# Reordering of the per-turn schedule on ScalarE, VectorE and TensorE in the four-layer graph kernel

A Trainium2 kernel in raw Bass, reviewed for correctness before it was run.

## The reference

~~~python
import numpy as np
import jax
import jax.numpy as jnp
def _softmax(x, axis=-1):
    return jax.nn.softmax(x, axis=axis)
def _gelu(x):
    return jax.nn.gelu(x, approximate=True)
def _silu(x):
    return jax.nn.silu(x)
def _sigmoid(x):
    return jax.nn.sigmoid(x)
def _layernorm(x, axis=-1, eps=1e-05):
    m = jnp.mean(x, axis=axis, keepdims=True)
    v = jnp.var(x, axis=axis, keepdims=True)
    return (x - m) / jnp.sqrt(v + eps)
def _scatter_add(tgt, idx, src, axis=0):
    return tgt.at[idx].add(src)
def _segment_sum(src, seg, n):
    return jax.ops.segment_sum(src, seg, n)
kernel_name = 'mk_adj_preln_d4_adj_r2_2029e1'
def setup_inputs(seed: int=0):
    np.random.seed(seed)
    _w = jnp.asarray
    def _rec_inputs():
        import jax
        import jax.numpy as jnp
        _gk = jax.random.key(seed)
        x = -0.0002928 + 1 * jax.random.normal(jax.random.fold_in(_gk, 1), (128, 128, 256), jnp.float32)
        _a = jax.random.bernoulli(jax.random.fold_in(_gk, 2), 0.0625, (128, 128, 128))
        _a = jnp.logical_or(_a, jnp.swapaxes(_a, -1, -2))
        _a = jnp.logical_or(_a, jnp.eye(128, dtype=bool))
        _af = _a.astype(jnp.float32)
        _af = _af * jax.random.uniform(jax.random.fold_in(_gk, 3), (128, 128, 128), jnp.float32, 0.05, 1)
        adj = _af
        _nm = jnp.ones((128, 128), dtype=bool)
        nodemask = _nm
        return (x, adj, nodemask)
    x, adj, nodemask = _rec_inputs()
    def _L0_gnn_setup():
        import jax, jax.numpy as jnp
        import numpy as np
        B, N, DIN, DOUT, K = (4, 1024, 256, 256, 3)
        key = jax.random.key(seed)
        ks = jax.random.split(key, 8)
        X = jax.random.normal(ks[0], (B, N, DIN), dtype=jnp.float32)
        A = jax.random.uniform(ks[1], (B, N, N), dtype=jnp.float32)
        Wv = jax.random.normal(ks[2], (DIN, DOUT), dtype=jnp.float32) * 0.02
        bv = jax.random.normal(ks[3], (DOUT,), dtype=jnp.float32) * 0.02
        aw = jax.random.normal(ks[4], (2 * DOUT, 1), dtype=jnp.float32) * 0.05
        ab = jax.random.normal(ks[5], (1,), dtype=jnp.float32) * 0.05
        Wk = jax.random.normal(ks[6], (K, DIN, DOUT), dtype=jnp.float32) * 0.02
        bk = jax.random.normal(ks[7], (K, DOUT), dtype=jnp.float32) * 0.02
        return {'X': X, 'A': A, 'Wv': Wv, 'bv': bv, 'aw': aw, 'ab': ab, 'Wk': Wk, 'bk': bk}
    _L0_gnn_all = _L0_gnn_setup()
    _L0_gnn_in = {k: v for k, v in _L0_gnn_all.items() if k in ('Wv', 'bv', 'aw', 'ab', 'Wk', 'bk')}
    del _L0_gnn_all
    def _L1_gnn_setup():
        import jax, jax.numpy as jnp
        import numpy as np
        IN_F = 256
        OUT_F = 256
        ALPHA = 0.2
        NEG_INF = -9000000000000000.0
        key = jax.random.key(seed)
        k1, k2, k3, k4 = jax.random.split(key, 4)
        B, S = (8, 1024)
        hidden_state = jax.random.normal(k1, (B, S, IN_F), dtype=jnp.float32)
        adjacent_matrix = jax.random.uniform(k2, (B, S, S), dtype=jnp.float32)
        bound = 1.0 / np.sqrt(IN_F)
        W = jax.random.uniform(k3, (IN_F, OUT_F), dtype=jnp.float32, minval=-bound, maxval=bound)
        a_bound = 1.414 * np.sqrt(6.0 / (2 * OUT_F + 1))
        a = jax.random.uniform(k4, (2 * OUT_F, 1), dtype=jnp.float32, minval=-a_bound, maxval=a_bound)
        return {'hidden_state': hidden_state, 'adjacent_matrix': adjacent_matrix, 'W': W, 'a': a}
    _L1_gnn_all = _L1_gnn_setup()
    _L1_gnn_in = {k: v for k, v in _L1_gnn_all.items() if k in ('W', 'a')}
    del _L1_gnn_all
    def _L2_gnn_setup():
        import jax, jax.numpy as jnp
        import numpy as np
        B, N, F_IN, F_HID, F_OUT = (32, 512, 256, 256, 256)
        def _gcn_layer(x, adj, W, b):
            support = jnp.einsum('bnf,fh->bnh', x, W)
            return jnp.einsum('bnm,bmh->bnh', adj, support) + b
        key = jax.random.key(seed)
        ks = jax.random.split(key, 8)
        def xavier(k, fan_in, fan_out):
            bound = float(np.sqrt(6.0 / (fan_in + fan_out)))
            return jax.random.uniform(k, (fan_in, fan_out), jnp.float32, -bound, bound)
        return {'batch_graph': jax.random.normal(ks[0], (B, N, F_IN), jnp.float32), 'adj': jax.random.uniform(ks[1], (B, N, N), jnp.float32), 'W1': xavier(ks[2], F_IN, F_HID), 'b1': jnp.zeros((F_HID,), jnp.float32), 'W2': xavier(ks[3], F_HID, F_HID), 'b2': jnp.zeros((F_HID,), jnp.float32), 'W3': xavier(ks[4], F_HID, F_OUT), 'b3': jnp.zeros((F_OUT,), jnp.float32)}
    _L2_gnn_all = _L2_gnn_setup()
    _L2_gnn_in = {k: v for k, v in _L2_gnn_all.items() if k in ('W1', 'b1', 'W2', 'b2', 'W3', 'b3')}
    del _L2_gnn_all
    def _L3_gnn_setup():
        import jax, jax.numpy as jnp
        import numpy as np
        HEADS = 8
        DIM_HEAD = 64
        LA = 0.33
        LD = 0.33
        LG = 0.33
        key = jax.random.key(seed)
        ks = jax.random.split(key, 6)
        B, N, D = (4, 512, 256)
        inner = HEADS * DIM_HEAD
        x = jax.random.normal(ks[0], (B, N, D), jnp.float32)
        mask = jax.random.uniform(ks[1], (B, N)) < 0.9
        adjacency_mat = (jax.random.uniform(ks[2], (B, N, N)) < 0.05).astype(jnp.float32)
        distance_mat = jax.random.uniform(ks[3], (B, N, N), jnp.float32) * 5.0
        W_qkv = jax.random.normal(ks[4], (D, inner * 3), jnp.float32) * 0.02
        W_out = jax.random.normal(ks[5], (inner, D), jnp.float32) * 0.02
        b_out = jnp.zeros((D,), jnp.float32)
        return {'x': x, 'mask': mask, 'adjacency_mat': adjacency_mat, 'distance_mat': distance_mat, 'W_qkv': W_qkv, 'W_out': W_out, 'b_out': b_out}
    _L3_gnn_all = _L3_gnn_setup()
    _L3_gnn_in = {k: v for k, v in _L3_gnn_all.items() if k in ('W_qkv', 'W_out', 'b_out')}
    del _L3_gnn_all
    return {'x': x, 'adj': adj, 'nodemask': nodemask, 'L0_gnn_Wv': _L0_gnn_in['Wv'], 'L0_gnn_bv': _L0_gnn_in['bv'], 'L0_gnn_aw': _L0_gnn_in['aw'], 'L0_gnn_ab': _L0_gnn_in['ab'], 'L0_gnn_Wk': _L0_gnn_in['Wk'], 'L0_gnn_bk': _L0_gnn_in['bk'], 'L1_gnn_W': _L1_gnn_in['W'], 'L1_gnn_a': _L1_gnn_in['a'], 'L2_gnn_W1': _L2_gnn_in['W1'], 'L2_gnn_b1': _L2_gnn_in['b1'], 'L2_gnn_W2': _L2_gnn_in['W2'], 'L2_gnn_b2': _L2_gnn_in['b2'], 'L2_gnn_W3': _L2_gnn_in['W3'], 'L2_gnn_b3': _L2_gnn_in['b3'], 'L3_gnn_W_qkv': _L3_gnn_in['W_qkv'], 'L3_gnn_W_out': _L3_gnn_in['W_out'], 'L3_gnn_b_out': _L3_gnn_in['b_out']}
def reference(x, adj, nodemask, L0_gnn_Wv, L0_gnn_bv, L0_gnn_aw, L0_gnn_ab, L0_gnn_Wk, L0_gnn_bk, L1_gnn_W, L1_gnn_a, L2_gnn_W1, L2_gnn_b1, L2_gnn_W2, L2_gnn_b2, L2_gnn_W3, L2_gnn_b3, L3_gnn_W_qkv, L3_gnn_W_out, L3_gnn_b_out):
    import jax
    import jax.numpy as jnp
    def _L0_gnn_ref(X, A, Wv, bv, aw, ab, Wk, bk):
        import jax, jax.numpy as jnp
        import numpy as np
        B, N, DIN, DOUT, K = (4, 1024, 256, 256, 3)
        d = Wv.shape[1]
        Xw = X @ Wv + bv
        sj = Xw @ aw[:d, 0]
        si = Xw @ aw[d:, 0]
        e = jax.nn.leaky_relu(sj[:, None, :] + si[:, :, None] + ab[0], negative_slope=0.2)
        alpha_matrix = A * jnp.exp(e)
        transition = alpha_matrix / (jnp.sum(alpha_matrix, axis=-1, keepdims=True) + 1e-12)
        H = jnp.zeros(X.shape[:-1] + (d,), dtype=X.dtype)
        Xk = X
        for k in range(Wk.shape[0]):
            H = H + Xk @ Wk[k] + bk[k]
            Xk = jnp.einsum('bij,bjd->bid', transition, Xk)
        return jax.nn.relu(H)
    def _L1_gnn_ref(hidden_state, adjacent_matrix, W, a):
        import jax, jax.numpy as jnp
        import numpy as np
        IN_F = 256
        OUT_F = 256
        ALPHA = 0.2
        NEG_INF = -9000000000000000.0
        Wh = jnp.einsum('bsi,io->bso', hidden_state, W)
        Wh1 = Wh @ a[:OUT_F, :]
        Wh2 = Wh @ a[OUT_F:, :]
        e = Wh1 + jnp.swapaxes(Wh2, 1, 2)
        e = jax.nn.leaky_relu(e, negative_slope=ALPHA)
        attention = jnp.where(adjacent_matrix > 0.5, e, NEG_INF)
        attention = jax.nn.softmax(attention, axis=1)
        h_prime = jnp.einsum('bst,bto->bso', attention, Wh)
        return jax.nn.elu(h_prime)
    def _L2_gnn_ref(batch_graph, adj, W1, b1, W2, b2, W3, b3):
        import jax, jax.numpy as jnp
        import numpy as np
        B, N, F_IN, F_HID, F_OUT = (32, 512, 256, 256, 256)
        def _gcn_layer(x, adj, W, b):
            support = jnp.einsum('bnf,fh->bnh', x, W)
            return jnp.einsum('bnm,bmh->bnh', adj, support) + b
        x = jax.nn.relu(_gcn_layer(batch_graph, adj, W1, b1))
        x = jax.nn.relu(_gcn_layer(x, adj, W2, b2))
        out = _gcn_layer(x, adj, W3, b3)
        return out
    def _L3_gnn_ref(x, mask, adjacency_mat, distance_mat, W_qkv, W_out, b_out):
        import jax, jax.numpy as jnp
        import numpy as np
        HEADS = 8
        DIM_HEAD = 64
        LA = 0.33
        LD = 0.33
        LG = 0.33
        B, N, _ = x.shape
        scale = DIM_HEAD ** (-0.5)
        qkv = (x @ W_qkv).reshape(B, N, HEADS, 3, DIM_HEAD)
        q, k, v = (jnp.transpose(qkv[..., i, :], (0, 2, 1, 3)) for i in range(3))
        dots = jnp.einsum('bhid,bhjd->bhij', q, k) * scale
        big = jnp.finfo(dots.dtype).max
        m2 = mask[:, None, :, None] & mask[:, None, None, :]
        dots = jnp.where(m2, dots, -big)
        attn = jax.nn.softmax(dots, axis=-1) * LA
        adj = jnp.where(m2, adjacency_mat[:, None], 0.0)
        dist = jnp.where(m2, distance_mat[:, None], big)
        attn = attn + LG * adj + LD * jnp.exp(-dist)
        out = jnp.einsum('bhij,bhjd->bhid', attn, v)
        out = jnp.transpose(out, (0, 2, 1, 3)).reshape(B, N, HEADS * DIM_HEAD)
        return out @ W_out + b_out
    h = jnp.maximum(_layernorm(x, axis=-1), 0.0)
    x = x + _L0_gnn_ref(h, adj, L0_gnn_Wv, L0_gnn_bv, L0_gnn_aw, L0_gnn_ab, L0_gnn_Wk, L0_gnn_bk)
    h = jnp.maximum(_layernorm(x, axis=-1), 0.0)
    x = x + _L1_gnn_ref(h, adj, L1_gnn_W, L1_gnn_a)
    h = jnp.maximum(_layernorm(x, axis=-1), 0.0)
    x = x + _L2_gnn_ref(h, adj, L2_gnn_W1, L2_gnn_b1, L2_gnn_W2, L2_gnn_b2, L2_gnn_W3, L2_gnn_b3)
    h = jnp.maximum(_layernorm(x, axis=-1), 0.0)
    x = x + _L3_gnn_ref(h, nodemask, adj, adj, L3_gnn_W_qkv, L3_gnn_W_out, L3_gnn_b_out)
    return x
_drawn_inputs = setup_inputs
def setup_inputs(seed=0):
    import zlib
    import numpy as np
    out = dict(_drawn_inputs(seed))
    spreads = {'L2_gnn_b1': (0.0, 0.31),
     'L2_gnn_b2': (0.0, 0.8),
     'L2_gnn_b3': (0.0, 2.0),
     'L3_gnn_b_out': (0.0, 2.0)}
    factors = {'L0_gnn_Wv': 8.0, 'L0_gnn_bv': 64.0, 'L0_gnn_aw': 8.0, 'L1_gnn_a': 6.524}
    for name, (base, spread) in spreads.items():
        noise = np.random.default_rng([zlib.crc32(name.encode()), seed]).standard_normal(out[name].shape)
        drawn = base * np.exp(spread * noise) if base else spread * noise
        out[name] = jnp.asarray(drawn.astype(out[name].dtype))
    for name, factor in factors.items():
        out[name] = (out[name] * factor).astype(out[name].dtype)
    return out
~~~

## The kernel before

This version passed the check below.

Parts that the change does not touch are left out, as marked.

~~~python
import concourse.bass as bass
from concourse import mybir
from contextlib import ExitStack
def build(nc, x, adj, nodemask, l0_wv, l0_bv, l0_aw, l0_ab, l0_wk, l0_bk, l1_w, l1_a,
          l2_w1, l2_b1, l2_w2, l2_b2, l2_w3, l2_b3, l3_wqkv, l3_wout, l3_bout, out):
    fp32 = mybir.dt.float32
    f32r = mybir.dt.float32r
    bf16 = mybir.dt.bfloat16
    ALU = mybir.AluOpType
    ACT = mybir.ActivationFunctionType
    AX = mybir.AxisListType
    GRAPHS, N, D = x.shape
    P = 128
    C = D // P
    G = 2
    PAIRS = GRAPHS // G
    HEADS = 8
    DH = l3_wout.shape[0] // HEADS
    INNER = HEADS * DH
    HP = HEADS // 2
    KHOPS = l0_wk.shape[0]
    EXT = D + 2
    EPS = 1e-5
    ROW_EPS = 1e-12
    SLOPE = 0.2
    NEG_INF = -9e15
    CAP = 3e38
    BIG = 2.0 ** 127
    SCALE = float(DH) ** -0.5
    LA = LG = 0.33
    ctx = ExitStack()
    with ctx:
        def sb(name, shape, dt=fp32):
            return ctx.enter_context(nc.sbuf_tensor(name, shape, dt))
# ... lines 35 to 155 left out
        f = ctx.enter_context(nc.psum_tensor("f", [P, 4, 512], fp32))
        s_banks = ctx.enter_context(nc.psum_tensor("s_banks", [P, 4, 512], fp32))
        HALF = HEADS // 2
        BANKS = (2, 3, 0, 1)
# ... lines 160 to 168 left out
        sem = {n: ctx.enter_context(nc.semaphore(n)) for n in names}
        for k in range(4):
            for n in ("stats", "mv", "veps", "rstd", "hn", "dots", "nm", "pr", "ri", "pn", "PT", "at"):
                sem[f"{n}{k}"] = ctx.enter_context(nc.semaphore(f"{n}_{k}"))
# ... lines 173 to 313 left out
        def _(act):
# ... lines 315 to 345 left out
            def f_att1(n):
# ... lines 347 to 350 left out
                p.then_inc(sem["p1"], 1)
            def f_scaled(n):
                act.wait_ge(sem["rden1"], n)
                for g in range(G):
                    w = act.activation(whs[:, g, :], f[:, 2 + g, 0:D], ACT.Copy, scale=rden1[:, g:g + 1])
                w.then_inc(sem["whs"], 1)
            def f_elu(n):
                act.wait_ge(sem["mn"], n)
                act.activation(ex[:, :, :], mn[:, :, :], ACT.Exp).then_inc(sem["ex"], 1)
            def f_zt(n):
                act.wait_ge(sem["ZT"], n)
                copy(zt_hi[:, :, :], f[:, 1, :]).then_inc(sem["zt_hi"], 1)
            def f_exp_adj(n):
                act.wait_ge(sem["adjs"], n)
                act.activation(ed[:, :, :], adjs[:, :, :], ACT.Exp, scale=-1.0).then_inc(sem["ed"], 1)
            def s_relu(made, bank, bias, done, n):
                act.wait_ge(sem[made], n)
                for tile, name in ((y_hi, f"{done}_hi"), (y, done)):
                    for c in range(C):
                        r = act.activation(tile[:, c, :], bank[:, c * G * N:(c + 1) * G * N], ACT.Relu, bias=bias[:, c:c + 1])
                    r.then_inc(sem[name], 1)
            def s_sup(made, bank, done, n):
                act.wait_ge(sem[made], n)
                copy(sup[:, :, :], s_banks[:, bank, :]).then_inc(sem[done], 1)
            def s_h3(n):
                act.wait_ge(sem["T_h3"], n)
                for c in range(C):
                    act.activation(h3_hi[:, c, :, :], s_banks[:, 2, c * G * N:(c + 1) * G * N], ACT.Relu)\
                        .then_inc(sem["h3_hi"], 1)
            def s_q(n):
                act.wait_ge(sem["Q"], n)
                act.activation(qT[:, :, :, :], s_banks[:, 0:2, :], ACT.Copy, scale=SCALE).then_inc(sem["q"], 1)
            def s_k_even(n):
                act.wait_ge(sem["K"], n)
                copy(kbd[0:DH, :, :, 0, :], s_banks[0:DH, 2:4, :].rearrange("p b (q n) -> p (b q) n", n=N))\
                    .then_inc(sem["k_even"], 1)
            def s_v(n):
                act.wait_ge(sem["V"], n)
                copy(v[:, :, :], s_banks[:, 0:2, :]).then_inc(sem["v"], 1)
            def s_exps(q, n):
                act.wait_ge(sem[f"nm{q}"], n)
                for i in range(HALF):
                    e = act.activation(half(pr, q)[:, i, :], s_banks[:, BANKS[q], i * N:(i + 1) * N], ACT.Exp,
                                       bias=half(nm, q)[:, i:i + 1], accum_out=half(rs, q)[:, i:i + 1])
                e.then_inc(sem[f"pr{q}"], 1)
            def s_ot(g, n):
                act.wait_ge(sem[f"PV{g}"], n)
                copy(ot_hi[:, g, :, :], s_banks[:, BANKS[2 * g], :]).then_inc(sem[f"ot{g}_hi"], 1)
            def turn(f0, f1, s):
                if s is not None:
                    s_sup("SA", 2, "supa", s)
                if f0 is not None:
                    f_h0(f0, f1)
                    f_x_copy(f0, f1)
                if s is not None:
                    s_relu("Y2", s_banks[:, 3, :], gb2, "y2", s)
                if f0 is not None:
                    f_s2(f0)
                if s is not None:
                    s_sup("SB", 1, "supb", s)
                if f1 is not None:
                    f_h1(f1)
                if f0 is not None:
                    f_exp0(f0)
                if f1 is not None:
                    f_exp_adj(f1)
                if s is not None:
                    s_h3(s)
                if f1 is not None:
                    f_att1(f1)
                if s is not None:
                    s_q(s)
                if f0 is not None:
                    f_adj(f0, f1)
                if f1 is not None:
                    f_scaled(f1)
                if s is not None:
                    s_k_even(s)
                if f1 is not None:
                    f_elu(f1)
                if s is not None:
                    s_v(s)
                if f0 is not None:
                    f_trT(f0)
                if s is not None:
                    for q in range(4):
                        s_exps(q, s)
                if f1 is not None:
                    f_zt(f1)
                if s is not None:
                    s_ot(0, s)
                if f1 is not None:
                    s_relu("Y1", f[:, 3, :], gb1, "y1", f1)
                if f0 is not None:
                    f_s1(f0)
                if s is not None:
                    s_ot(1, s)
            act.wait_ge(sem["w_in3"], 16 * 8)
            turn(1, None, None)
            turn(2, 1, None)
            with act.Fori(1, PAIRS - 1) as t:
                turn(t + 2, t + 1, t)
            turn(None, PAIRS, PAIRS - 1)
            turn(None, None, PAIRS)
        @block.vector
        def _(dve):
            dve.wait_ge(sem["w_in"], 16 * (LOADS1 - 3))
            wl1 = w_raw[:, :, 3 * D:4 * D]
            k = 0
            for c in range(C):
                for j in range(2):
                    dve.tensor_tensor_reduce(out=junk[:, k, :], in0=wv_raw[:, c, :], in1=aw_bc[:, j, :], scale=1.0,
                                             scalar=0.0, op0=ALU.mult, op1=ALU.add, accum_out=att0[:, c, j:j + 1])
                    dve.tensor_tensor_reduce(out=junk[:, k + 1, :], in0=wl1[:, c, :], in1=a_bc[:, j, :], scale=1.0,
                                             scalar=0.0, op0=ALU.mult, op1=ALU.add, accum_out=att1[:, c, j:j + 1])
                    k += 2
            for j in range(2):
                last = dve.tensor_tensor_reduce(out=junk[:, k + j, :], in0=bv_bc[:, :], in1=aw_bc[:, j, :], scale=1.0,
                                                scalar=0.0, op0=ALU.mult, op1=ALU.add, accum_out=c_part[:, j:j + 1])
            last.then_inc(sem["w_att"], 1)
            dve.wait_ge(sem["w_att"], 1)
            dve.tensor_tensor(c_part[:, 2:3], c_part[:, 0:1], c_part[:, 1:2], ALU.add).then_inc(sem["w_c"], 1)
            dve.tensor_tensor(bsum_a[:, :], bk_bc[:, 0, :], bk_bc[:, 1, :], ALU.add).then_inc(sem["w_bsa"], 1)
            dve.wait_ge(sem["w_c"], 1)
            dve.tensor_tensor(c0[:, :], c_part[:, 2:3], ab_bc[:, :], ALU.add).then_inc(sem["w_c0"], 1)
            dve.wait_ge(sem["w_bsa"], 1)
            dve.tensor_tensor(bsum[:, :], bsum_a[:, :], bk_bc[:, 2, :], ALU.add)
            zero_col = [(k_hi, k_lo), (w1_hi, w1_lo)]
            for hi, lo in zero_col:
                for w in (hi, lo):
                    tail = w[:, :, :, D + 1:EXT] if w in (k_hi, k_lo) else w[:, :, D + 1:EXT]
                    last = dve.memset(tail.bitcast(fp32), 0.0)
            last.then_inc(sem["pad2_set"], 1)
            def hi_part(hi, full):
                return dve.tensor_copy(hi, full)
            def lo_part(lo, full, hi):
                return dve.tensor_tensor(lo, full, hi.bitcast(fp32), ALU.subtract)
            cols0 = [(k_hi[:, :, j, 0:D], k_lo[:, :, j, 0:D], w_raw[:, :, j * D:(j + 1) * D]) for j in range(KHOPS)]
            cols1 = [(k_hi[:, :, j, D:D + 1], k_lo[:, :, j, D:D + 1], att0[:, :, 1:2]) for j in range(KHOPS)]
            cols2 = [(w1_hi[:, :, 0:D], w1_lo[:, :, 0:D], wl1), (w1_hi[:, :, D:D + 1], w1_lo[:, :, D:D + 1], att1[:, :, 1:2])]
            cols3 = [(v0_hi[:, :, :], v0_lo[:, :, :], att0[:, :, 0:1].broadcast_to([P, C, P])),
                     (v1_hi[:, :, :], v1_lo[:, :, :], att1[:, :, 0:1].broadcast_to([P, C, P]))]
# ... lines 493 to 580 left out
            def f_cap(n):
                dve.wait_ge(sem["adjT"], n)
                dve.tensor_scalar(cap[:, :, :], adj_ji[:, :, :], 0.5, CAP, ALU.is_gt, ALU.mult).then_inc(sem["cap"], 1)
            def f_logits1(n):
                dve.wait_ge(sem["Wh"], n)
                dve.tensor_copy(wh2[:, :], f[:, 2:4, D]).then_inc(sem["wh2"], 1)
# ... lines 587 to 627 left out
                                  ALU.mult).then_inc(sem["bT"], 1)
            def s_x3(n):
                dve.wait_ge(sem["x2b"], n)
                for g in range(G):
                    dve.wait_ge(sem["OUT"], n * G - (G - 1 - g))
                    dve.tensor_tensor(x3[:, g, :], s_banks[:, g, 0:D], x2b[:, g, :], ALU.add)\
                        .then_inc(sem["x3"], 1)
            def s_k_odd(n):
                dve.wait_ge(sem["K"], n)
                dve.tensor_copy(kbd[DH:P, :, :, 1, :], s_banks[DH:P, 2:4, :].rearrange("p b (q n) -> p (b q) n", n=N))\
                    .then_inc(sem["k_odd"], 1)
            def s_max(q, n):
                dve.wait_ge(sem[f"dots{q}"], n)
                dve.tensor_reduce(half(nm, q), s_banks[:, BANKS[q], :].rearrange("p (h n) -> p h n", n=N),
                                  AX.X, ALU.max, negate=True).then_inc(sem[f"nm{q}"], 1)
            def s_rsum(q, n):
                dve.wait_ge(sem[f"pr{q}"], n)
                dve.reciprocal(half(ri, q), half(rs, q)).then_inc(sem[f"ri{q}"], 1)
            def s_at(q, n):
                dve.wait_ge(sem[f"PT{q}"], n)
                dve.tensor_tensor(half(at, q), s_banks[:, BANKS[q], :].rearrange("p (h n) -> p h n", n=N),
                                  bT[:, q // 2, :].unsqueeze(1).broadcast_to([P, HALF, N]), ALU.add).then_inc(sem[f"at{q}"], 1)
            def s_y_lo(layer, n):
                dve.wait_ge(sem[f"y{layer}"], n)
                dve.tensor_tensor(y_lo[:, :, :], y[:, :, :], y_hi[:, :, :].bitcast(fp32), ALU.subtract)\
                    .then_inc(sem[f"y{layer}_lo"], 1)
            def f_zt_lo(n):
                dve.wait_ge(sem["zt_hi"], n)
                dve.tensor_tensor(zt_lo[:, :, :].rearrange("p c n -> p (c n)"), f[:, 1, :],
                                  zt_hi[:, :, :].bitcast(fp32).rearrange("p c n -> p (c n)"), ALU.subtract)\
                    .then_inc(sem["zt_lo"], 1)
            def s_ot_lo(g, n):
                dve.wait_ge(sem[f"ot{g}_hi"], n)
                dve.tensor_tensor(ot_lo[:, g, :, :].rearrange("p h n -> p (h n)"), s_banks[:, BANKS[2 * g], :],
                                  ot_hi[:, g, :, :].bitcast(fp32).rearrange("p h n -> p (h n)"), ALU.subtract)\
                    .then_inc(sem[f"ot{g}_lo"], 1)
            def s_x4(n):
                dve.wait_ge(sem["W"], n)
                dve.wait_ge(sem["x3b"], n)
                dve.wait_ge(sem["out_done"], 16 * n)
                dve.scalar_tensor_tensor(x4[:, :, :], s_banks[:, 1, :].rearrange("p (g d) -> p g d", g=G), LA, x3b[:, :, :],
                                         ALU.mult, ALU.add).then_inc(sem["x4"], 1)
            def turn(fn, f0, f1, s, so):
                if f1 is not None:
                    dve.wait_ge(sem["x1"], f1)
                    norm_stats(1, x1, f1)
                if s is not None:
                    s_bT(s)
                if f0 is not None:
                    lo_relu(0, f[:, 0, :], h0_hi, h0_lo, f0)
                if f1 is not None:
                    norm_apply(1, x1, f1)
                if so is not None:
                    s_x4(so)
                if s is not None:
                    s_y_lo(2, s)
                if f0 is not None:
                    f_si(f0)
                    f_logits0(f0)
                if s is not None:
                    s_x3(s)
                    norm_stats(3, x3, s, sem["x3"])
                if f1 is not None:
                    lo_relu(1, s_banks[:, 2, :], h1_hi, h1_lo, f1)
                if s is not None:
                    norm_apply(3, x3, s)
                if f1 is not None:
                    f_logits1(f1)
                if s is not None:
                    lo_relu(3, s_banks[:, 2, :], h3_hi, h3_lo, s)
                if f1 is not None:
                    f_maxima1(f1)
                if f0 is not None:
                    f_transition(f0)
                if f1 is not None:
                    f_rden(f1)
                if f0 is not None:
                    f_cap(f0)
                if s is not None:
                    s_k_odd(s)
                if f1 is not None:
                    f_x2(f1)
                    f_x2_sum(f1)
                    dve.wait_ge(sem["x2"], f1)
                    norm_stats(2, x2, f1)
                if s is not None:
                    s_max(0, s)
                    s_max(1, s)
                if f1 is not None:
                    norm_apply(2, x2, f1)
                if s is not None:
                    s_rsum(0, s)
                if f1 is not None:
                    f_h2(f1)
                if s is not None:
                    s_max(2, s)
                    s_rsum(1, s)
                    s_max(3, s)
                    s_at(0, s)
                    s_rsum(2, s)
                    s_at(1, s)
                    s_rsum(3, s)
                if f1 is not None:
                    f_zt_lo(f1)
                if s is not None:
                    s_at(2, s)
                    s_ot_lo(0, s)
                    s_at(3, s)
                if fn is not None:
                    f_norm0(fn)
                if f1 is not None:
                    f_mask(f1)
                if fn is not None:
                    norm_apply(0, x0, fn)
                if f1 is not None:
                    s_y_lo(1, f1)
                if s is not None:
                    s_ot_lo(1, s)
                if f0 is not None:
                    f_x1(f0)
            turn(1, None, None, None, None)
            turn(2, 1, None, None, None)
            turn(3, 2, 1, None, None)
            turn(4, 3, 2, 1, None)
            with dve.Fori(2, PAIRS - 2) as t:
                turn(t + 3, t + 2, t + 1, t, t - 1)
            turn(None, PAIRS, PAIRS - 1, PAIRS - 2, PAIRS - 3)
            turn(None, None, PAIRS, PAIRS - 1, PAIRS - 2)
            turn(None, None, None, PAIRS, PAIRS - 1)
            turn(None, None, None, None, PAIRS)
        @block.tensor
        def _(pe):
            def mm(o, lhsT, rhs, start=True, stop=True, **kw):
                return pe.matmul(o, lhsT, rhs, start=start, stop=stop, **kw)
            def chunks3(o, pairs, start=True, stop=True, **kw):
                for i, (lh, ll, rh, rl) in enumerate(pairs):
                    mm(o, ll, rh, start=start and i == 0, stop=False, **kw)
                    mm(o, lh, rl, start=False, stop=False, **kw)
                    last = mm(o, lh, rh, start=False, stop=stop and i == len(pairs) - 1, **kw)
                return last
            def transposes(bank, k, n):
                for g in range(G):
                    pe.wait_ge(sem[f"hn{k}"], n * G - (G - 1 - g))
                    for c in range(C):
                        o = (c * G + g) * N
                        tile = hn[k]
                        last = pe.transpose(bank[:, o:o + N], tile[:, g, c * P:(c + 1) * P], ident[:, :])
                return last
            def hi_first(banks, by_chunk=None):
                for c in range(C):
                    if by_chunk is not None:
                        by_chunk(c)
                    for bank in banks:
                        for r, (o, early, _) in enumerate(bank):
                            for i in range(2):
                                mm(o, *early[c * 2 + i], start=(c == 0 and r == 0 and i == 0), stop=False,
                                   skip_group_check=True)
            def lo_last(banks):
                for bank in banks:
                    for o, _, late in bank:
                        for a, b in late:
                            last = mm(o, a, b, start=False, skip_group_check=True)
                return last
            def as_moving(o, w_hi, w_lo, h_hi, h_lo):
                early = [(w(c), h_hi[:, c, :, :]) for c in range(C) for w in (w_lo, w_hi)]
                return o, early, [(w_hi(c), h_lo[:, c, :, :]) for c in range(C)]
            def as_stationary(o, g, h_hi, h_lo, w_hi, w_lo):
                early = [(h_hi[:, c, g, :], w(c)) for c in range(C) for w in (w_lo, w_hi)]
                return o, early, [(h_lo[:, c, g, :], w_hi(c)) for c in range(C)]
            def by_node(hi, lo, g, w_hi, w_lo):
                return [(hi[:, c, g, :], lo[:, c, g, :], w_hi(c), w_lo(c)) for c in range(C)]
            def f_transpose_h(n, f1):
                if f1 is not None:
                    pe.wait_ge(sem["s1"], f1)
                transposes(f[:, 0, :], 0, n).then_inc(sem["T_h0"], 1)
            def f_transpose_adj(n, f1):
                pe.wait_ge(sem["adj_in"], 16 * n)
                if f1 is not None:
                    pe.wait_ge(sem["z1"], f1)
                for g in range(G):
                    last = pe.transpose(f[:, 1, g * N:(g + 1) * N], adj_ij[:, g, :], ident[:, :])
                last.then_inc(sem["T_adj"], 1)
            def f_logits0(n):
                pe.wait_ge(sem["h0_lo"], n)
                chunks3(s_banks[:, 3, 0:G * N], [(v0_hi[:, c, :], v0_lo[:, c, :], h0_hi[:, c, :, :], h0_lo[:, c, :, :])
                                           for c in range(C)]).then_inc(sem["E0"], 1)
            def f_hop2(n, f1):
                pe.wait_ge(sem["h0_lo"], n)
                if f1 is not None:
                    pe.wait_ge(sem["xt"], f1)
                for g in range(G):
                    last = chunks3(f[:, 2 + g, 0:EXT], by_node(h0_hi, h0_lo, g, lambda c: k_hi[:, c, 2, :],
                                                               lambda c: k_lo[:, c, 2, :]))
                last.then_inc(sem["S2p"], 1)
            def f_hop1(n, f1):
                pe.wait_ge(sem["h0_lo"], n)
                for g in range(G):
                    chunks3(f[:, 0, g * D:(g + 1) * D], by_node(h0_hi, h0_lo, g, lambda c: k_hi[:, c, 1, 0:D],
                                                                lambda c: k_lo[:, c, 1, 0:D]),
                            start=(g == 0), stop=False, skip_group_check=True)
            def f_trT(n):
                pe.wait_ge(sem["tr"], n)
                pe.wait_ge(sem["adjT"], n)
                for g in range(G):
                    last = pe.transpose(f[:, 1, g * N:(g + 1) * N], tr[:, g, :], ident[:, :])
                last.then_inc(sem["TT"], 1)
            def f_aggregate(bank, src, made, done, n):
                pe.wait_ge(sem["trT"], n)
                pe.wait_ge(sem[made], n)
                for g in range(G):
                    last = mm(f[:, bank, g * D:(g + 1) * D], trT[:, g, :], src[:, g, 0:D], start=False,
                              skip_group_check=True)
                last.then_inc(sem[done], 1)
            def f_hop0(n, s):
                if s is not None:
                    pe.wait_ge(sem["rx"], s)
                for g in range(G):
                    chunks3(f[:, 2, g * D:(g + 1) * D], by_node(h0_hi, h0_lo, g, lambda c: k_hi[:, c, 0, 0:D],
                                                                lambda c: k_lo[:, c, 0, 0:D]),
                            start=(g == 0), stop=False, skip_group_check=True)
            def f_transpose1(n, f0):
                transposes(s_banks[:, 2, :], 1, n).then_inc(sem["T_h1"], 1)
            def f_products1(n, f0, s):
                pe.wait_ge(sem["h1_hi"], n)
                logits = [[as_moving(f[:, 1, 0:G * N], lambda c: v1_hi[:, c, :], lambda c: v1_lo[:, c, :], h1_hi, h1_lo)]]
                wh = [[as_stationary(f[:, 2 + g, 0:EXT], g, h1_hi, h1_lo, lambda c: w1_hi[:, c, :], lambda c: w1_lo[:, c, :])]
                      for g in range(G)]
                if s is not None:
                    pe.wait_ge(sem["bT"], s)
                hi_first(logits)
                if f0 is not None:
                    pe.wait_ge(sem["s2"], f0)
                hi_first(wh)
                pe.wait_ge(sem["h1_lo"], n)
                lo_last(logits)
                lo_last(wh).then_inc(sem["Wh"], 1)
            def f_attend1(n):
                pe.wait_ge(sem["whs"], n)
                for g in range(G):
                    last = mm(f[:, 2, g * D:(g + 1) * D], p1[:, g, :], whs[:, g, :])
                last.then_inc(sem["Hp"], 1)
            def f_aggregate_h(n, s):
                pe.wait_ge(sem["h2"], n)
                pe.wait_ge(sem["adjs"], n)
                for c in range(C):
                    for g in range(G):
                        o = (c * G + g) * N
                        last = mm(f[:, 1, o:o + N], h2[:, g, c * P:(c + 1) * P], adjs[:, g, :])
                last.then_inc(sem["ZT"], 1)
            def s_mask(n):
                pe.wait_ge(sem["mrow"], n)
                for g in range(G):
                    last = mm(f[:, 1, g * N:(g + 1) * N], mrow0[:, g, :], mrow0[:, g, :])
                last.then_inc(sem["MM"], 1)
            def s_first(n):
                pe.wait_ge(sem["zt_lo"], n)
                for o in range(C):
                    cols = slice(o * P, (o + 1) * P)
                    last = chunks3(f[:, 3, o * G * N:(o + 1) * G * N],
                                   [(g1_hi[:, c, cols], g1_lo[:, c, cols], zt_hi[:, c, :], zt_lo[:, c, :]) for c in range(C)])
                last.then_inc(sem["Y1"], 1)
            def s_support(bank, w_hi, w_lo):
                return [[as_stationary(s_banks[:, bank, g * D:(g + 1) * D], g, y_hi[:, :, :].rearrange("p c (g n) -> p c g n", g=G),
                                       y_lo[:, :, :].rearrange("p c (g n) -> p c g n", g=G),
                                       lambda c: w_hi[:, c, :], lambda c: w_lo[:, c, :]) for g in range(G)]]
            def s_support_a(n):
                a = s_support(2, g2_hi, g2_lo)
                pe.wait_ge(sem["y1_lo"], n)
                hi_first(a)
                lo_last(a).then_inc(sem["SA"], 1)
            def s_support_b(n):
                pe.wait_ge(sem["y2_hi"], n)
                pe.wait_ge(sem["x4"], n)
                b = s_support(1, g3_hi, g3_lo)
                hi_first(b)
                pe.wait_ge(sem["y2_lo"], n)
                lo_last(b).then_inc(sem["SB"], 1)
            def s_second(n):
                pe.wait_ge(sem["supa"], n)
                for o in range(C):
                    for g in range(G):
                        at_ = (o * G + g) * N
                        last = mm(s_banks[:, 3, at_:at_ + N], sup[:, g, o * P:(o + 1) * P], adjs[:, g, :])
                last.then_inc(sem["Y2"], 1)
            def s_third(n):
                pe.wait_ge(sem["supb"], n)
                for g in range(G):
                    mm(s_banks[:, g, 0:D], adjs[:, g, :], sup[:, g, :]).then_inc(sem["OUT"], 1)
            def s_transpose3(n):
                transposes(s_banks[:, 2, :], 3, n).then_inc(sem["T_h3"], 1)
            def s_heads(kind, bank, n):
                def region(hp):
                    a = kind * INNER + hp * P
                    return as_moving(s_banks[:, bank + hp // 2, (hp % 2) * G * N:(hp % 2 + 1) * G * N],
                                     lambda c: qkv_hi[:, c, a:a + P], lambda c: qkv_lo[:, c, a:a + P], h3_hi, h3_lo)
                return [[region(hp) for hp in range(b * HP // 2, (b + 1) * HP // 2)] for b in range(2)]
            def s_queries(n):
                q = s_heads(0, 0, n)
                hi_first(q, lambda c: pe.wait_ge(sem["h3_hi"], n * C - (C - 1 - c)))
                pe.wait_ge(sem["h3_lo"], n)
                lo_last(q).then_inc(sem["Q"], 1)
# ... lines 929 to 936 left out
                a = 2 * INNER
                for g in range(G):
                    last = chunks3(s_banks[:, g, :], by_node(h3_hi, h3_lo, g, lambda c: qkv_hi[:, c, a:a + INNER],
                                                       lambda c: qkv_lo[:, c, a:a + INNER]))
                last.then_inc(sem["V"], 1)
            def s_dots(q, n):
                if q == 0:
                    pe.wait_ge(sem["k_even"], n)
                    pe.wait_ge(sem["k_odd"], n)
                if q == 2:
                    pe.wait_ge(sem["v"], n)
                g, bank = q // 2, s_banks[:, BANKS[q], :]
                mm(bank, mrow[:, g, :], mbig[:, g, :].unsqueeze(1).broadcast_to([P, HALF, N]), stop=False,
                   skip_group_check=True)
                for i in range(2):
                    hp = 2 * (q % 2) + i
                    last = mm(bank[:, i * 2 * N:(i + 1) * 2 * N], qT[:, hp, g, :], kbd[:, hp, g, :, :], start=False,
                              skip_group_check=True)
                last.then_inc(sem[f"dots{q}"], 1)
            def s_transpose_p(q, n):
                pe.wait_ge(sem[f"pn{q}"], n)
                for i in range(HALF):
                    last = pe.transpose(s_banks[:, BANKS[q], i * N:(i + 1) * N], half(pn, q)[:, i, :], ident[:, :])
                last.then_inc(sem[f"PT{q}"], 1)
            def s_attend(q, n):
                g = q // 2
                pe.wait_ge(sem[f"at{q}"], n)
                for i in range(HALF):
                    h = HALF * (q % 2) + i
                    rows, hp = (h % 2) * DH, h // 2
                    last = mm(s_banks[rows:rows + DH, BANKS[2 * g], hp * N:(hp + 1) * N], v[:, g, h * DH:(h + 1) * DH],
                              at[:, g, h, :])
                if q % 2 == 1:
                    last.then_inc(sem[f"PV{g}"], 1)
            def s_project(g, n):
                pe.wait_ge(sem[f"ot{g}_lo"], n)
                if g == 0:
                    pe.wait_ge(sem["at3"], n)
                last = chunks3(s_banks[:, 1, g * D:(g + 1) * D], [(ot_hi[:, g, hp, :], ot_lo[:, g, hp, :],
                                                                   wout_hi[:, hp, :], wout_lo[:, hp, :]) for hp in range(HP)])
                if g == G - 1:
                    last.then_inc(sem["W"], 1)
            def turn(f0, f1, s, so):
                if s is not None:
                    s_support_a(s)
                if f0 is not None:
                    f_transpose_h(f0, f1)
                if so is not None:
                    s_project(1, so)
                if s is not None:
                    s_second(s)
                if f0 is not None:
                    f_hop2(f0, f1)
                if s is not None:
                    s_support_b(s)
                if f0 is not None:
                    f_logits0(f0)
                if f1 is not None:
                    f_transpose1(f1, f0)
                if s is not None:
                    s_third(s)
                if f0 is not None:
                    f_hop1(f0, f1)
                if f1 is not None:
                    f_products1(f1, f0, s)
                if s is not None:
                    s_transpose3(s)
                if f0 is not None:
                    f_transpose_adj(f0, f1)
                if s is not None:
                    s_queries(s)
                    s_keys(s, f0)
                if f1 is not None:
                    f_attend1(f1)
                if s is not None:
                    s_values(s)
                if f0 is not None:
                    f_trT(f0)
                if s is not None:
                    for q in range(4):
                        s_dots(q, s)
                if f0 is not None:
                    f_aggregate(0, s2, "s2", "A0", f0)
                if s is not None:
                    s_transpose_p(0, s)
                if f1 is not None:
                    f_aggregate_h(f1, s)
                if s is not None:
                    s_transpose_p(1, s)
                    s_attend(0, s)
                if f0 is not None:
                    f_hop0(f0, f1)
                if s is not None:
                    s_transpose_p(2, s)
                    s_attend(1, s)
                    s_transpose_p(3, s)
                if f1 is not None:
                    s_first(f1)
                if s is not None:
                    s_attend(2, s)
                    s_project(0, s)
                    s_attend(3, s)
                if f1 is not None:
                    s_mask(f1)
                if f0 is not None:
                    f_aggregate(2, s1, "s1", "B0", f0)
            pe.wait_ge(sem["id_set"], 1)
            pe.wait_ge(sem["w_split"], 1)
            pe.wait_ge(sem["pad2_set"], 1)
            turn(1, None, None, None)
            pe.wait_ge(sem["w_g1"], 1)
            turn(2, 1, None, None)
            pe.wait_ge(sem["pad_set"], 1)
            pe.wait_ge(sem["w_ready"], 1)
            turn(3, 2, 1, None)
            with pe.Fori(2, PAIRS - 1) as t:
                turn(t + 2, t + 1, t, t - 1)
            turn(None, PAIRS, PAIRS - 1, PAIRS - 2)
            turn(None, None, PAIRS, PAIRS - 1)
            turn(None, None, None, PAIRS)
_INS = ["x", "adj", "nodemask", "L0_gnn_Wv", "L0_gnn_bv", "L0_gnn_aw", "L0_gnn_ab", "L0_gnn_Wk", "L0_gnn_bk",
        "L1_gnn_W", "L1_gnn_a", "L2_gnn_W1", "L2_gnn_b1", "L2_gnn_W2", "L2_gnn_b2", "L2_gnn_W3", "L2_gnn_b3",
        "L3_gnn_W_qkv", "L3_gnn_W_out", "L3_gnn_b_out"]
def kernel(**inputs):
    import numpy as _np
    import concourse.bacc as _bacc
    from concourse import mybir as _mybir
    from concourse.bass_utils import run_bass_kernel_spmd as _run
    nc = _bacc.Bacc("TRN2", target_bir_lowering=False, num_devices=1)
    arrays, args = {}, []
    for name in _INS:
        a = _np.ascontiguousarray(inputs[name])
        if a.dtype == bool:
            a = a.view(_np.uint8)
        arrays[f"in_{name}"] = a
        args.append(nc.dram_tensor(f"in_{name}", a.shape, _mybir.dt.from_np(a.dtype), kind="ExternalInput").ap())
    shape = inputs["x"].shape
    args.append(nc.dram_tensor("out_x", shape, _mybir.dt.float32, kind="ExternalOutput").ap())
# ... lines 1075 to 1078 left out
~~~

## The change

The change shortens stalls in the software-pipelined turn, in which several pairs of graphs are in flight at different layers. On TensorE the transposes of the layer-3 normalised input move into the layer-1 products, ahead of their low-part matmuls, and the query products go ahead of the adjacency transposes, so that layer 3 starts sooner. VectorE and ScalarE are reordered to match: the layer-3 low part comes before the layer-1 logits, the `y` low part before the next normalisation, and the scaled `Wh` copy before the adjacency copy.

~~~diff
--- before.py
+++ after.py
@@ -419,12 +419,12 @@
                 if f1 is not None:
                     f_att1(f1)
                 if s is not None:
                     s_q(s)
+                if f1 is not None:
+                    f_scaled(f1)
                 if f0 is not None:
                     f_adj(f0, f1)
-                if f1 is not None:
-                    f_scaled(f1)
                 if s is not None:
                     s_k_even(s)
                 if f1 is not None:
                     f_elu(f1)
@@ -690,13 +690,12 @@
                 if f1 is not None:
                     lo_relu(1, s_banks[:, 2, :], h1_hi, h1_lo, f1)
                 if s is not None:
                     norm_apply(3, x3, s)
+                if s is not None:
+                    lo_relu(3, s_banks[:, 2, :], h3_hi, h3_lo, s)
                 if f1 is not None:
                     f_logits1(f1)
-                if s is not None:
-                    lo_relu(3, s_banks[:, 2, :], h3_hi, h3_lo, s)
-                if f1 is not None:
                     f_maxima1(f1)
                 if f0 is not None:
                     f_transition(f0)
                 if f1 is not None:
@@ -736,12 +735,11 @@
                 if fn is not None:
                     f_norm0(fn)
                 if f1 is not None:
                     f_mask(f1)
+                    s_y_lo(1, f1)
                 if fn is not None:
                     norm_apply(0, x0, fn)
-                if f1 is not None:
-                    s_y_lo(1, f1)
                 if s is not None:
                     s_ot_lo(1, s)
                 if f0 is not None:
                     f_x1(f0)
@@ -858,8 +856,10 @@
                 if f0 is not None:
                     pe.wait_ge(sem["s2"], f0)
                 hi_first(wh)
                 pe.wait_ge(sem["h1_lo"], n)
+                if s is not None:
+                    s_transpose3(s)
                 lo_last(logits)
                 lo_last(wh).then_inc(sem["Wh"], 1)
             def f_attend1(n):
                 pe.wait_ge(sem["whs"], n)
@@ -999,13 +999,12 @@
                     f_hop1(f0, f1)
                 if f1 is not None:
                     f_products1(f1, f0, s)
                 if s is not None:
-                    s_transpose3(s)
+                    s_queries(s)
                 if f0 is not None:
                     f_transpose_adj(f0, f1)
                 if s is not None:
-                    s_queries(s)
                     s_keys(s, f0)
                 if f1 is not None:
                     f_attend1(f1)
                 if s is not None:
~~~

## The check

The check is the build for the chip, then a run in the instruction-level simulator with its race detector on. The run must end, and the outputs must be finite and agree with the reference within bounds. The ways it can end:

A. it passes
B. a data race: two accesses to the same memory (SBUF, PSUM or DRAM) that nothing orders, a PSUM bank conflict among them
C. a semaphore race: a wait that different increments can meet, or an increment or clear that is not ordered with a wait and can change what the wait sees
D. deadlock or hang: instructions wait on each other for ever, whether the build finds the cycle, the simulator stops, or the run times out
E. NaN or inf turns up in an output or on the way
F. wrong values: finite, but they differ from the reference by more than the check allows
G. a read of memory that was never written or still holds another tile's data, or an access out of bounds
H. the build refuses the kernel: no space, an operand or instruction that the hardware rules do not allow, or a check of the builder such as low-precision accumulation
I. the chip stops the program with an error

## The review, before the run

**TensorE turn: who issues `s_transpose3`.** This place deserves the least trust. The old `turn` issued it under `if s is not None:`. After the change its only call is inside `f_products1(n, f0, s)`, and `turn` calls that only under `if f1 is not None:`. The two conditions differ in part of the turn list:

- `turn(1, None, None, None)` and `turn(2, 1, None, None)`: `s` is None, so no transpose is due.
- `turn(3, 2, 1, None)`: issued for pair 1.
- `Fori(2, PAIRS - 1)` with `turn(t + 2, t + 1, t, t - 1)`: issued for pairs 2 to PAIRS-2.
- `turn(None, PAIRS, PAIRS - 1, PAIRS - 2)`: issued for PAIRS-1.
- `turn(None, None, PAIRS, PAIRS - 1)`: `f1` is None and `s` is PAIRS. `f_products1` is skipped, and the transposes with it.

With 128 graphs and G = 2, PAIRS is 64. `T_h3` is incremented once per `s_transpose3`, so it stops at 63.

ScalarE's last turn, `turn(None, None, PAIRS)`, runs `s_h3(64)`, which waits for `sem["T_h3"]` at 64. It therefore never makes the last two `h3_hi` increments, and `h3_hi` stays at 126.

TensorE in the same turn passes `s_support_a`, `s_second`, `s_support_b` and `s_third`. It then enters `s_queries(64)`, whose chunk 0 waits for `h3_hi >= 64*2 - 1 = 127`. VectorE stops in `lo_relu(3, ...)` for pair 64, which needs the same `T_h3`/`h3_hi` chain. No shown line but `s_transpose3` increments `T_h3`. All three engines wait for ever, and the last pair's output is never written.

**Could something fail earlier, in turns 1 to 63?**

- Bank `s_banks[:, 2, :]`: `f_transpose1` fills it; `f_h1` and `lo_relu(1)` read it. `f_products1` waits for `h1_hi` and for `h1_lo` before the moved `s_transpose3`, so both readers are done.
- Open accumulation: the logits and `wh` groups in `f[:, 1..3]` are open while the transposes write `s_banks[:, 2]`. That is another bank, so neither their data nor their written-bits are touched.
- `hn3` wait inside `f_products1`: VectorE's `norm_apply(3)` needs `OUT` from the earlier `s_third` and not `Wh`. No cycle.
- `lo_relu(3)` ahead of `f_logits1`: it needs `h3_hi`. ScalarE reaches `s_h3` after `f_h1`, `f_exp0` and `f_exp_adj`, none of which appears to need `f_logits1`. `T_h3` now comes before `Wh`, so this order is consistent.
- `f_logits1` keeps its own `dve.wait_ge(sem["Wh"], n)`, so it loses no ordering that came from `T_h3` following `Wh`.
- `s_queries` ahead of `f_transpose_adj`: it writes banks 0 and 1, whose `OUT` values were read by `s_x3` before `hn3`. `f_transpose_adj` keeps its own `z1` wait for `f[:, 1]`.
- `s_keys` writes banks 2 and 3 after `s_queries` has waited for `h3_lo`, so the readers of bank 2 are done.
- `f_scaled` ahead of `f_adj`: it waits for `rden1`, made by `f_rden` before `f_cap` on VectorE. `f_cap` is the operation that needs `adjT`. `f_transition` should use `adj_ij` and the exponentials, not the ScalarE adjacency copy; its body is not shown.
- `s_y_lo(1)` ahead of `norm_apply(0)`: `y1` comes from `s_relu("Y1")`, which needs `s_first`, hence `zt_lo` and the pair's earlier attention steps. All of these are issued earlier on VectorE. The old readers of `y_lo` finished before `Y1` in TensorE order.

**Shapes, dtypes, numerics.** No operand, tile, dtype or arithmetic changes, so a build refusal or a numeric fault is unlikely. The missing work is guarded by waits, so stale data is not consumed either.

Chances: A 2%, B 2%, C 1%, D 93%, E 0%, F 1%, G 1%, H 0%, I 0%.

Forecast: D

## The result

The version deadlocked.

~~~text
DeadlockException: Deadlock detected!
simulate(): machine quiescent with 68 timeline(s) still parked — deadlock:
  core 0 I-1364: parked on SemWait { wait: SyncWait { sync_type: semaphore, id: 188, ant_name: Some("h3_hi"), wait_mode: sem_ge_imm, wait_value: Some(128), wait_reg: None }, receive_overhead_ns: 7 }
  core 0 I-1366: parked on DeviceAcquire { device: Engine { engine: DVE, component: WAIT_STAGE }, role: OTHER, parts: DeviceParts { mask: 65535, mode: 0 } }
  core 0 I-1368: parked on DeviceAcquire { device: Engine { engine: DVE, component: WAIT_STAGE }, role: OTHER, parts: DeviceParts { mask: 65535, mode: 0 } }
  core 0 I-1370: parked on DeviceAcquire { device: Engine { engine: DVE, component: WAIT_STAGE }, role: OTHER, parts: DeviceParts { mask: 65535, mode: 0 } }
  core 0 I-1372: parked on DeviceAcquire { device: Engine { engine: DVE, component: WAIT_STAGE }, role: OTHER, parts: DeviceParts { mask: 65535, mode: 0 } }
  core 0 I-1374: parked on DeviceAcquire { device: Engine { engine: DVE, component: WAIT_STAGE }, role: OTHER, parts: DeviceParts { mask: 65535, mode: 0 } }
  core 0 I-1376: parked on DeviceAcquire { device: Engine { engine: DVE, component: WAIT_STAGE }, role: OTHER, parts: DeviceParts { mask: 65535, mode: 0 } }
  core 0 I-1378: parked on DeviceAcquire { device: Engine { engine: DVE, component: WAIT_STAGE }, role: OTHER, parts: DeviceParts { mask: 65535, mode: 0 } }
  core 0 I-1380: parked on DeviceAcquire { device: Engine { engine: DVE, component: WAIT_STAGE }, role: OTHER, parts: DeviceParts { mask: 65535, mode: 0 } }
  core 0 I-1388: parked on DeviceAcquire { device: Engine { engine: DVE, component: ISSUE_QUEUE }, role: OTHER, parts: DeviceParts { mask: 65535, mode: 0 } }
  core 0 I-150: parked on SemWait { wait: SyncWait { sync_type: semaphore, id: 205, ant_name: Some("x4"), wait_mode: sem_ge_imm, wait_value: Some(65), wait_reg: None }, receive_overhead_ns: 0 }
  core 0 I-2523: parked on DeviceAcquire { device: Engine { engine: PE, component: WAIT_STAGE }, role: OTHER, parts: DeviceParts { mask: 65535, mode: 0 } }
  core 0 I-2523: parked on SemWait { wait: SyncWait { sync_type: semaphore, id: 188, ant_name: Some("h3_hi"), wait_mode: sem_ge_imm, wait_value: Some(127), wait_reg: None }, receive_overhead_ns: 29 }
  core 0 I-2524: parked on DeviceAcquire { device: Engine { engine: PE, component: WAIT_STAGE }, role: OTHER, parts: DeviceParts { mask: 65535, mode: 0 } }
  core 0 I-2525: parked on DeviceAcquire { device: Engine { engine: PE, component: WAIT_STAGE }, 
~~~

## The repair

A later version passed the same check. Against the failing version:

~~~diff
--- before.py
+++ after.py
@@ -839,32 +839,34 @@
             def f_hop0(n, s):
                 if s is not None:
                     pe.wait_ge(sem["rx"], s)
                 for g in range(G):
                     chunks3(f[:, 2, g * D:(g + 1) * D], by_node(h0_hi, h0_lo, g, lambda c: k_hi[:, c, 0, 0:D],
                                                                 lambda c: k_lo[:, c, 0, 0:D]),
                             start=(g == 0), stop=False, skip_group_check=True)
             def f_transpose1(n, f0):
                 transposes(s_banks[:, 2, :], 1, n).then_inc(sem["T_h1"], 1)
-            def f_products1(n, f0, s):
+            def f_products1(n):
+                return ([[as_moving(f[:, 1, 0:G * N], lambda c: v1_hi[:, c, :], lambda c: v1_lo[:, c, :], h1_hi, h1_lo)]],
+                        [[as_stationary(f[:, 2 + g, 0:EXT], g, h1_hi, h1_lo, lambda c: w1_hi[:, c, :], lambda c: w1_lo[:, c, :])]
+                         for g in range(G)])
+            def f_products1_hi(n, f0, s):
                 pe.wait_ge(sem["h1_hi"], n)
-                logits = [[as_moving(f[:, 1, 0:G * N], lambda c: v1_hi[:, c, :], lambda c: v1_lo[:, c, :], h1_hi, h1_lo)]]
-                wh = [[as_stationary(f[:, 2 + g, 0:EXT], g, h1_hi, h1_lo, lambda c: w1_hi[:, c, :], lambda c: w1_lo[:, c, :])]
-                      for g in range(G)]
                 if s is not None:
                     pe.wait_ge(sem["bT"], s)
+                logits, wh = f_products1(n)
                 hi_first(logits)
                 if f0 is not None:
                     pe.wait_ge(sem["s2"], f0)
                 hi_first(wh)
+            def f_products1_lo(n):
                 pe.wait_ge(sem["h1_lo"], n)
-                if s is not None:
-                    s_transpose3(s)
+                logits, wh = f_products1(n)
                 lo_last(logits)
                 lo_last(wh).then_inc(sem["Wh"], 1)
             def f_attend1(n):
                 pe.wait_ge(sem["whs"], n)
                 for g in range(G):
                     last = mm(f[:, 2, g * D:(g + 1) * D], p1[:, g, :], whs[:, g, :])
                 last.then_inc(sem["Hp"], 1)
             def f_aggregate_h(n, s):
                 pe.wait_ge(sem["h2"], n)
@@ -907,19 +909,21 @@
                 for o in range(C):
                     for g in range(G):
                         at_ = (o * G + g) * N
                         last = mm(s_banks[:, 3, at_:at_ + N], sup[:, g, o * P:(o + 1) * P], adjs[:, g, :])
                 last.then_inc(sem["Y2"], 1)
             def s_third(n):
                 pe.wait_ge(sem["supb"], n)
                 for g in range(G):
                     mm(s_banks[:, g, 0:D], adjs[:, g, :], sup[:, g, :]).then_inc(sem["OUT"], 1)
-            def s_transpose3(n):
+            def s_transpose3(n, f1):
+                if f1 is not None:
+                    pe.wait_ge(sem["h1_lo"], f1)
                 transposes(s_banks[:, 2, :], 3, n).then_inc(sem["T_h3"], 1)
             def s_heads(kind, bank, n):
                 def region(hp):
                     a = kind * INNER + hp * P
                     return as_moving(s_banks[:, bank + hp // 2, (hp % 2) * G * N:(hp % 2 + 1) * G * N],
                                      lambda c: qkv_hi[:, c, a:a + P], lambda c: qkv_lo[:, c, a:a + P], h3_hi, h3_lo)
                 return [[region(hp) for hp in range(b * HP // 2, (b + 1) * HP // 2)] for b in range(2)]
             def s_queries(n):
                 q = s_heads(0, 0, n)
@@ -992,19 +996,23 @@
                 if f0 is not None:
                     f_logits0(f0)
                 if f1 is not None:
                     f_transpose1(f1, f0)
                 if s is not None:
                     s_third(s)
                 if f0 is not None:
                     f_hop1(f0, f1)
                 if f1 is not None:
-                    f_products1(f1, f0, s)
+                    f_products1_hi(f1, f0, s)
+                if s is not None:
+                    s_transpose3(s, f1)
+                if f1 is not None:
+                    f_products1_lo(f1)
                 if s is not None:
                     s_queries(s)
                 if f0 is not None:
                     f_transpose_adj(f0, f1)
                 if s is not None:
                     s_keys(s, f0)
                 if f1 is not None:
                     f_attend1(f1)
                 if s is not None:
~~~

## Which parts matter

Each of these was run through the same check:

- only the part of the repair at lines 859 to 861 (from `pe.wait_ge(sem["h1_lo"], n)`) of the failing version: deadlocked, as before

## Why

**The fault.** The change removed `s_transpose3(s)` from the TensorE `turn`, where it stood under `if s is not None:`. Its only remaining call is inside `f_products1(n, f0, s)`:

`if s is not None:`
`s_transpose3(s)`

`turn` calls `f_products1` only under `if f1 is not None:`. The transposes for pair `s` therefore run only in turns that also hold a layer-1 pair.

**The arithmetic.** `x` has 128 graphs and G = 2, so PAIRS = 64. `turn(3, 2, 1, None)` transposes pair 1, the loop `pe.Fori(2, PAIRS - 1)` pairs 2 to 62, and `turn(None, PAIRS, PAIRS - 1, PAIRS - 2)` pair 63. The next call, `turn(None, None, PAIRS, PAIRS - 1)`, has `f1` None and `s` = 64. It skips `f_products1`, so `T_h3` stops at 63.

**Who waits for whom.**
- TensorE in that turn passes the point where the transposes used to stand and reaches `s_queries(64)`. Its first chunk waits for `h3_hi` at `n * C - (C - 1 - c)` = 64·2 − 1 = 127.
- ScalarE, in its last turn, is at `s_h3(64)`. That waits for `T_h3` at 64 and comes before the last two `h3_hi` increments, so `h3_hi` stays at 126.
- VectorE, in its turn with `s` = 64, is at `lo_relu(3, ...)`. The body is left out, but the printed wait for `h3_hi` at 128 = 64·2 fits it.

TensorE and VectorE wait for ScalarE. ScalarE waits for an increment that no remaining instruction makes. At the root this is a missing producer and not a cycle.

The tool prints the two `h3_hi` waits, 127 on PE and 128 with DVE instructions queued behind it. It also prints a wait for `x4` at 65. `s_support_b(1)` already waits for `x4` at 1 before any `s_x4` has run, so the left-out lines must raise `x4` once at the start. A value of 65 then means all 64 pairs are done, which fits a final store. The ScalarE wait on `T_h3` is not in the printed part of the message.

**The repair.** The line that cures the fault is the call in `turn`: `s_transpose3(s, f1)` under `if s is not None:`, between `f_products1_hi` and `f_products1_lo`. Pair 64 gets its transposes again and `T_h3` reaches 64. This is a cure, because the missing work is restored and no wait is weakened.

The split into `f_products1_hi` and `f_products1_lo` keeps the transposes between the high and low parts. The builder `f_products1(n)` only lets both halves share their operand lists. The guarded `h1_lo` wait in `s_transpose3` keeps the order against the readers of `s_banks[:, 2, :]`, because the transposes now precede the wait in `f_products1_lo`. It plays no part in ending the hang.

The part at lines 859 to 861, run alone, still deadlocked. Those lines hold the nested call, but that part does not supply the call in `turn`. The other parts were not run separately.

The repair leaves the ScalarE and VectorE reorderings in place, and also `s_queries` ahead of `f_transpose_adj`. The repaired version passed, so none of these is the fault.

A smaller repair would keep the nested call and add `s_transpose3(s)` in `turn` for `s` set and `f1` None (not run).

**Not settled.** The parked values of the partial run are not printed, nor is the engine that holds the `x4` wait.

## On a chip

The fault would hang a chip as well: ScalarE would wait for a 64th `T_h3` increment that the program does not contain, and the last pair would never be written. This rests on the code and on the Trainium skill's "Debugging Trainium Hangs", which lists an unsatisfiable set of semaphore waits among the causes of kernel hangs.

## The review in hindsight

The review was right. The deciding step was to compare the old guard of `s_transpose3` with the guard of its new caller, and then to list the TensorE `turn` calls with their arguments, up to the one where the guards differ. That list showed `turn(None, None, PAIRS, PAIRS - 1)` as the one call with `s` set and `f1` None.

It then carried the count through: `T_h3` stops at 63, `h3_hi` at 126, and TensorE waits at 127 in `s_queries(64)`. The tool printed exactly that 127, and a VectorE-side wait at 128 on the same semaphore. The statement that the last pair's output is never written fits the parked wait for `x4` at 65.

The orders it cleared for the earlier turns (`s_queries` before `f_transpose_adj`, `f_scaled` before `f_adj`, the VectorE moves) all remain in the version that passed. No real flaw shows.

## What to carry to other kernels

When a call moves into a helper in a software-pipelined schedule, compare the guard it had with the guard of the helper's caller. Write out every prologue, loop and epilogue turn with its arguments, and look for turns where one guard holds and the other does not. Then count the moved increment over all turns against the largest value waited for: here 63 increments met a wait for 64, and only the drain turn showed it.
